# A change to a kernel

A Trainium2 kernel in Tile for eight cores. Each change is traced through the code before it is run; then its result is given, and at the end why.

## The inputs

From the reference program:

~~~python
kernel_name = 'mk_adaln_d1_jaxref_r2_a84835'
~~~

The reference program's inputs, by name, type and shape, before any split over the cores:

~~~text
L0_attn_x: bfloat16 [4, 2048, 512]
L0_attn_W_kv_down: bfloat16 [512, 128]
L0_attn_W_k_up: bfloat16 [128, 512]
L0_attn_W_v_up: bfloat16 [128, 512]
L0_attn_W_q: bfloat16 [512, 512]
L0_attn_W_q_rope: bfloat16 [512, 32]
L0_attn_W_k_rope: bfloat16 [128, 32]
L0_attn_W_o: bfloat16 [512, 512]
L0_ffn_W_r: bfloat16 [512, 512]
L0_ffn_W_k: bfloat16 [512, 512]
L0_ffn_W_v: bfloat16 [512, 512]
L0_ffn_mu_r: bfloat16 [512]
L0_ffn_mu_k: bfloat16 [512]
L0_c: bfloat16 [4, 512]
L0_wmod: bfloat16 [512, 3072]
~~~

## The kernel

This version passes the check below.

~~~python
import numpy as np
import concourse.bass as bass
from concourse import mybir
F32 = mybir.dt.float32
BF16 = mybir.dt.bfloat16
ACT = mybir.ActivationFunctionType
OP = mybir.AluOpType
T = 2048
D = 512
NH = 16
def input_shard_spec():
    return {
        "L0_attn_x": (("core_a", "core_b"), None, None),
        "L0_c": (("core_a", "core_b"), None),
    }
def _tables():
    inv = 1.0 / 10000.0 ** (np.arange(0, 32, 2, dtype=np.float32) / 32)
    fr = np.outer(np.arange(T, dtype=np.float32), inv.astype(np.float32)).astype(np.float32)
    cos, sin = np.cos(fr).T, np.sin(fr).T
    cs = np.concatenate([cos, cos, -sin, sin], axis=0).astype(np.float32)
    sel = np.zeros((2, 128, 2), np.float32)
    sel[0, :, 0] = 1.0
    sel[1, :, 1] = 1.0
    return np.ascontiguousarray(cs), sel
def kernel(tc, ins, outs):
    nc = tc.nc
    out = outs[0]
    x_d = ins["L0_attn_x"]
    cs_np, sel_np = _tables()
    cs_d = nc.inline_tensor(cs_np, name="rope_cs")
    sel_d = nc.inline_tensor(sel_np, name="half_sel")
    pid = nc.partition_id()
    half = pid % 2
    peer = pid + 1 - 2 * half
    offs = [512 * half, 512 * (3 - half), 512 * (1 - half), 1024 * (1 - half)]
    from contextlib import ExitStack
    with ExitStack() as st:
        E = st.enter_context
        cst = E(tc.tile_pool(name="cst", bufs=1))
        tmp = E(tc.tile_pool(name="tmp", bufs=2))
        ptp = E(tc.tile_pool(name="ptp", bufs=4))
        post = E(tc.tile_pool(name="post", bufs=1))
        ps_s = E(tc.tile_pool(name="ps_s", bufs=2, space=bass.MemoryType.PSUM))
        ps_a = E(tc.tile_pool(name="ps_a", bufs=1, space=bass.MemoryType.PSUM))
        ps_m = E(tc.tile_pool(name="ps_m", bufs=2, space=bass.MemoryType.PSUM))
        dr = E(tc.tile_pool(name="dr", bufs=1, space=bass.MemoryType.DRAM))
        cnt = [0]
        def mtile(shape, dt=F32):
            cnt[0] += 1
            return ps_m.tile(shape, dt, tag="m", name=f"m{cnt[0]}")
        x_own = cst.tile([128, 8, D], BF16, name="x_own")
        tabs = {}
        sel = cst.tile([128, 2], F32, name="sel")
        def xsrc(j):
            return x_d[0, bass.ds(offs[j], 512), :].rearrange("(t p) d -> p t d", p=128)
        nc.sync.dma_start(out=x_own[:, 0:4, :], in_=xsrc(0))
        cT = cst.tile([128, 4], BF16, name="cT")
        nc.scalar.dma_start(out=cT[:], in_=ins["L0_c"][:, :].rearrange("o (k p) -> p (o k)", p=128))
        wm_v = ins["L0_wmod"][:, :].rearrange("(k p) n -> p k n", p=128)
        def load_w(name, key, cols, eng):
            t = cst.tile([128, 4, cols], BF16, name=name)
            eng.dma_start(out=t[:], in_=ins[key][:, :].rearrange("(k p) n -> p k n", p=128))
            return t
        wms = {}
        def load_wm(n, eng):
            wms[n] = tmp.tile([128, 4, 512], BF16, tag="ld", name=f"wm{n}", bufs=4)
            eng.dma_start(out=wms[n][:], in_=wm_v[:, :, 512 * n:512 * (n + 1)])
        load_wm(0, nc.scalar)
        load_wm(1, nc.scalar)
        wkvd = load_w("wkvd", "L0_attn_W_kv_down", 128, nc.sync)
        wku = cst.tile([128, 512], BF16, name="wku")
        nc.sync.dma_start(out=wku[:], in_=ins["L0_attn_W_k_up"][:, :])
        wvu = cst.tile([128, 512], BF16, name="wvu")
        nc.sync.dma_start(out=wvu[:], in_=ins["L0_attn_W_v_up"][:, :])
        wkr = cst.tile([128, 64], BF16, name="wkr")
        nc.sync.dma_start(out=wkr[:, 0:32], in_=ins["L0_attn_W_k_rope"][:, :])
        wqr = cst.tile([128, 4, 64], BF16, name="wqr")
        nc.sync.dma_start(out=wqr[:, :, 0:32], in_=ins["L0_attn_W_q_rope"][:, :].rearrange("(k p) n -> p k n", p=128))
        wq = load_w("wq", "L0_attn_W_q", 512, nc.sync)
        nc.sync.dma_start(out=sel[:], in_=sel_d[bass.ds(half, 1), :, :].rearrange("o p n -> p (o n)"))
        def load_tab(j):
            tabs[j] = tmp.tile([64, 512], F32, tag="tab", name=f"tab{j}")
            nc.sync.dma_start(out=tabs[j][:], in_=cs_d[:, bass.ds(offs[j], 512)])
        load_tab(0)
        load_tab(1)
        nc.sync.dma_start(out=x_own[:, 4:8, :], in_=xsrc(1))
        xt = {0: x_own[:, 0:4, :], 1: x_own[:, 4:8, :]}
        wo = load_w("wo", "L0_attn_W_o", 512, nc.sync)
        muk = cst.tile([128, 4], BF16, name="muk")
        mur = cst.tile([128, 4], BF16, name="mur")
        nc.sync.dma_start(out=muk[:], in_=ins["L0_ffn_mu_k"][:].rearrange("(k p) -> p k", p=128))
        nc.sync.dma_start(out=mur[:], in_=ins["L0_ffn_mu_r"][:].rearrange("(k p) -> p k", p=128))
        ident = cst.tile([128, 128], BF16, name="ident")
        nc.gpsimd.memset(ident[:], 0.0)
        nc.gpsimd.affine_select(out=ident[:], in_=ident[:], compare_op=OP.not_equal, fill=1.0, base=0, pattern=[[-1, 128]], channel_multiplier=1)
        mhalf = cst.tile([128, 8], F32, name="mhalf")
        nc.gpsimd.memset(mhalf[:], -0.5)
        nc.vector.tensor_copy(wkr[:, 32:48], wkr[:, 16:32])
        nc.vector.tensor_copy(wkr[:, 48:64], wkr[:, 0:16])
        nc.vector.tensor_copy(wqr[:, :, 32:48], wqr[:, :, 16:32])
        nc.vector.tensor_copy(wqr[:, :, 48:64], wqr[:, :, 0:16])
        cth = cst.tile([128, 4], F32, name="cth")
        nc.scalar.activation(cth[:], cT[:], ACT.Tanh, scale=0.5)
        sT = cst.tile([128, 4], BF16, name="sT")
        ch = cst.tile([128, 4], F32, name="ch")
        nc.vector.tensor_scalar(ch[:], cT[:], 0.5, None, OP.mult)
        nc.vector.scalar_tensor_tensor(sT[:], cth[:], 1.0, ch[:], OP.add, OP.mult)
        sTb = cst.tile([128, 4, 128], BF16, name="sTb")
        nc.vector.tensor_copy(sTb[:], sT[:].unsqueeze(2).broadcast_to([128, 4, 128]))
        mods = cst.tile([128, 16], F32, name="mods")
        def colmods(n, dst0, plus):
            p = mtile([128, 4])
            for j in range(4):
                for k in range(4):
                    nc.tensor.matmul(p[:, j:j + 1], wms[n][:, k, 128 * j:128 * (j + 1)], sT[:, k:k + 1], start=(k == 0), stop=(k == 3))
            nc.vector.tensor_scalar(mods[:, dst0:dst0 + 4], p[:], plus, None, OP.add)
        wz = ptp.tile([128, 512], BF16, tag="pt", name="wz")
        nc.vector.memset(wz[:], 0.0)
        wp = mtile([128, 512])
        for _ in range(20):
            nc.tensor.matmul(wp[:], wz[:, 0:128], wz[:], start=True, stop=True)
        colmods(0, 0, 0.0)
        colmods(1, 4, 1.0)
        gab = cst.tile([128, D], BF16, name="gab")
        gbb = cst.tile([128, D], BF16, name="gbb")
        wop = wo
        def gate_row(n, dst, k2):
            p = mtile([128, D])
            for k in range(4):
                nc.tensor.matmul(p[:], sTb[:, k, :], wms[n][:, k, :], start=(k == 0), stop=(k == 3))
            sg = post.tile([128, D], BF16, tag="d", name=f"sg{n}", bufs=2)
            nc.vector.tensor_scalar(sg[:], p[:], 0.0, 2.0, OP.is_ge, OP.mult)
            nc.vector.tensor_scalar(sg[:], sg[:], -1.0, None, OP.add)
            ab = post.tile([128, D], F32, tag="u", name=f"ab{n}")
            nc.vector.tensor_tensor(ab[:], p[:], sg[:], OP.mult)
            yield
            nc.vector.tensor_scalar(ab[:], ab[:], 0.25, k2, OP.max, OP.mult)
            nc.vector.tensor_tensor(dst[:], ab[:], sg[:], OP.mult)
            yield
        wT = {}
        def ffn_weight(name, key):
            nat = tmp.tile([128, 4, D], BF16, tag="ld", name=f"nat_{name}", bufs=4)
            nc.sync.dma_start(out=nat[:], in_=ins[key][:, :].rearrange("(k p) n -> p k n", p=128))
            t = cst.tile([128, 4, D], BF16, name=f"wT_{name}")
            wT[name] = t
            def step(c):
                def f():
                    p = mtile([128, 4, 128], BF16)
                    for k in range(4):
                        nc.tensor.transpose(p[:, k, :], nat[:, k, 128 * c:128 * (c + 1)], ident[:])
                    if name == "v":
                        nc.vector.tensor_tensor(t[:, c, :], p[:].rearrange("p a b -> p (a b)"), gbb[:], OP.mult)
                    else:
                        nc.vector.tensor_copy(t[:, c, :], p[:].rearrange("p a b -> p (a b)"))
                return f
            return [step(c) for c in range(4)]
        kp = cst.tile([128, 8, T], BF16, name="kp")
        qp = cst.tile([128, 8, 1024], BF16, name="qp")
        qf = qp
        vp = cst.tile([128, 16, NH, 33], BF16, name="vp")
        nc.gpsimd.memset(vp[:, :, :, 32:33], 1.0)
        done = set()
        def need(*tags):
            while not all(t in done for t in tags):
                yield "W"
        def mark(tag):
            done.add(tag)
        ctx = [dict() for _ in range(4)]
        def evac(j, n, o, i):
            if j < 2 and n % 2 == 0:
                nc.scalar.copy(o, i)
            else:
                nc.vector.tensor_copy(o, i)
        def pro_h(j):
            x, cx = xt[j], ctx[j]
            mv = tmp.tile([128, 4, 2], F32, tag="mv", name=f"mv{j}")
            ve = tmp.tile([128, 4], F32, tag="ve", name=f"ve{j}")
            rs = tmp.tile([128, 4], F32, tag="rs", name=f"rs{j}")
            xn = tmp.tile([128, 4, D], BF16, tag="xn", name=f"xn{j}", bufs=1)
            for t in range(4):
                bs = tmp.tile([128, 6], F32, tag="bs", name=f"bs{j}_{t}")
                nc.vector.bn_stats(bs[:], x[:, t, :])
                nc.vector.bn_aggr(mv[:, t, :], bs[:])
                if t == 1 and j:
                    yield
            nc.vector.tensor_scalar(ve[:], mv[:, :, 1], 1e-5, None, OP.add)
            nc.gpsimd.tensor_tensor(rs[:], ve[:], mhalf[:, 0:4], OP.pow)
            yield
            for t in range(4):
                nc.vector.tensor_scalar(xn[:, t, :], x[:, t, :], mv[:, t, 0:1], rs[:, t:t + 1], OP.subtract, OP.mult)
            yield
            hT = tmp.tile([128, 4, 512], BF16, tag="hT", name=f"hT{j}")
            cx["hT"] = hT
            for c in range(4):
                p = mtile([128, 4, 128], BF16)
                for t in range(4):
                    nc.tensor.transpose(p[:, t, :], xn[:, t, 128 * c:128 * (c + 1)], ident[:])
                o = hT[:, c, :]
                i = p[:].rearrange("p a b -> p (a b)")
                if c % 2 == 0:
                    nc.scalar.activation(o, i, ACT.Identity, bias=mods[:, c:c + 1], scale=mods[:, 4 + c:5 + c])
                else:
                    nc.vector.tensor_scalar(o, i, mods[:, 4 + c:5 + c], mods[:, c:c + 1], OP.mult, OP.add)
                yield
            p = mtile([128, 512])
            for c in range(4):
                nc.tensor.matmul(p[:], wkvd[:, c, :], hT[:, c, :], start=(c == 0), stop=(c == 3))
            ck = tmp.tile([128, 512], BF16, tag="ck", name=f"ck{j}")
            nc.vector.tensor_copy(ck[:], p[:])
            cx["ck"] = ck
            mark(("ck", j))
            yield
            mark(("cks", j))
            incs[f"ck{j}"] = cc.remote_dma_broadcast_einops(gck[j], ck[:], remote_sem=cc.sems[10 + j], repeat="R p f -> S R p f")
        def pro_recv():
            for j in range(2):
                cc.wait_inc(cc.sems[10 + j], incs[f"ck{j}"], acquire=[gck[j]])
            for j, sl in ((3, 1 - half), (2, 0)):
                if j == 3:
                    load_tab(3)
                ck = tmp.tile([128, 512], BF16, tag="cko", name=f"ck{j}")
                src = gck_t[bass.ds(sl, 1), :, :, :] if j == 3 else gck_t[0:1, :, :, :]
                src = src.rearrange("a (b h) p f -> a b h p f", h=2)[:, bass.ds(pid // 2, 1), bass.ds(1 - half, 1)]
                nc.sync.dma_start(out=ck[:], in_=src.rearrange("a b h p f -> p (a b h f)"))
                ctx[j]["ck"] = ck
        def rope(which, j):
            cx, c0 = ctx[j], 512 * j
            p = mtile([128, 512])
            if which == "k":
                nc.tensor.matmul(p[0:64, :], wkr[:], cx["ck"][:], start=True, stop=True)
            else:
                for c in range(4):
                    nc.tensor.matmul(p[0:64, :], wqr[:, c, :], cx["hT"][:, c, :], start=(c == 0), stop=(c == 3))
            t1 = tmp.tile([32, 512], F32, tag="t1", name=f"t1{which}{j}", bufs=1)
            t2 = tmp.tile([32, 512], F32, tag="t2", name=f"t2{which}{j}", bufs=1)
            nc.vector.tensor_tensor(t1[:], p[0:32, :], tabs[j][0:32, :], OP.mult)
            nc.vector.tensor_tensor(t2[:], p[32:64, :], tabs[j][32:64, :], OP.mult)
            r = tmp.tile([32, 512], BF16, tag="rp", name=f"rp{which}{j}")
            nc.vector.tensor_tensor(r[:], t1[:], t2[:], OP.add)
            dst = kp if which == "k" else qp
            for a in (32, 96):
                nc.sync.dma_start(out=dst[a:a + 32, :, c0:c0 + 512], in_=r[:].unsqueeze(1).broadcast_to([32, 8, 512]))
        def up(which, j):
            cx, c0 = ctx[j], 512 * j
            u = tmp.tile([128, 4, 512], BF16, tag="up", name=f"up{which}{j}")
            for m in range(4):
                p = mtile([128, 512])
                if which == "k":
                    nc.tensor.matmul(p[:], wku[:, 128 * m:128 * (m + 1)], cx["ck"][:], start=True, stop=True)
                else:
                    for c in range(4):
                        nc.tensor.matmul(p[:], wq[:, c, 128 * m:128 * (m + 1)], cx["hT"][:, c, :], start=(c == 0), stop=(c == 3))
                evac(j, m, u[:, m, :], p[:])
                if m < 3:
                    yield
            dst = kp if which == "k" else qp
            for a in range(4):
                lo = 64 * (a % 2)
                nc.sync.dma_start(out=dst[lo:lo + 32, (a // 2)::2, c0:c0 + 512], in_=u[32 * a:32 * (a + 1), :, :])
            yield
        def pro_k(j):
            rope("k", j)
            yield
            yield from up("k", j)
        def pro_q(j):
            rope("q", j)
            yield
            yield from up("q", j)
        def pro_v(j):
            for t in range(4):
                p = mtile([128, 512])
                nc.tensor.matmul(p[:], ctx[j]["ck"][:, 128 * t:128 * (t + 1)], wvu[:], start=True, stop=True)
                evac(j, t, vp[:, 4 * j + t, :, 0:32], p[:].rearrange("p (h d) -> p h d", d=32))
                yield
        def s_qf(p):
            def f():
                t = tmp.tile([128, 512], BF16, tag="qft", name=f"qft{p}", bufs=1)
                nc.vector.tensor_scalar(t[:], qp[:, p, 512:1024], sel[:, 0:1], None, OP.mult)
                u = tmp.tile([128, 512], BF16, tag="qfu", name=f"qfu{p}", bufs=1)
                nc.vector.tensor_scalar(u[:], qp[:, p, 0:512], sel[:, 1:2], None, OP.mult)
                nc.vector.tensor_tensor(qf[:, p, 0:512], t[:], u[:], OP.add)
            return f
        olow = [cst.tile([128, NH, 33], F32, name=f"olow{i}") for i in range(4)]
        ohx = [cst.tile([128, NH, 33], F32, name=f"ohx{i}") for i in range(4)]
        def segment(kind, i, on_start=None, on_end=None):
            def setup():
                if on_start:
                    on_start()
                if kind == "L":
                    return qp[:, :, 128 * i:128 * (i + 1)]
                if kind == "F":
                    return qf[:, :, 128 * i:128 * (i + 1)]
                return qp[:, :, 512 + 128 * i:512 + 128 * (i + 1)]
            if kind == "L":
                kts, diag = [i] + list(range(i)), i
            elif kind == "F":
                kts, diag = [12, 13, 14, 15], -1
            else:
                kts, diag = [4 + i] + list(range(4, 4 + i)) + [0, 1, 2, 3, 8, 9, 10, 11], 4 + i
            blocks = [(p, kt) for p in range(8) for kt in kts]
            c = {"acc": None, "q": None}
            out_groups = []
            for g0 in range(0, len(blocks), 4):
                out_groups.append(group(kind, i, g0, blocks, diag, c, setup, on_end))
            return out_groups
        def group(kind, i, g0, blocks, diag, c, setup, on_end):
            grp = blocks[g0:g0 + 4]
            st = {}
            def score():
                if g0 == 0:
                    c["q"] = setup()
                q = c["q"]
                s = ps_s.tile([128, 2, 512], F32, tag="s", name=f"s{kind}{i}_{g0}")
                for b, (p, kt) in enumerate(grp):
                    for h in range(2):
                        nc.tensor.matmul(
                            s[:, h, 128 * b:128 * (b + 1)],
                            kp[64 * h:64 * (h + 1), p, 128 * kt:128 * (kt + 1)],
                            q[64 * h:64 * (h + 1), p, :],
                            start=True, stop=True,
                        )
                pt = ptp.tile([128, 2, 512], BF16, tag="pt", name=f"pt{kind}{i}_{g0}")
                nc.scalar.activation(pt[:], s[:], ACT.Exp, scale=0.125)
                for b, (p, kt) in enumerate(grp):
                    if kt == diag:
                        a = pt[:, :, 128 * b:128 * (b + 1)]
                        nc.gpsimd.affine_select(out=a, in_=a, compare_op=OP.is_ge, fill=0.0, base=0, pattern=[[0, 2], [1, 128]], channel_multiplier=-1)
                st["pt"] = pt
            def pv():
                pt = st["pt"]
                total = 4 * (len(blocks) // 8) * 2
                for b, (p, kt) in enumerate(grp):
                    n = g0 + b
                    part = p // 4
                    if n % (len(blocks) // 2) == 0:
                        c["acc"] = [ps_a.tile([128, 512], F32, tag=f"acc{r}", name=f"acc{kind}{i}_{part}_{r}") for r in range(2)]
                        c["n"] = 0
                    acc = c["acc"]
                    for h in range(2):
                        hd = 2 * p + h
                        for r in range(2):
                            nc.tensor.matmul(
                                acc[r][:, 33 * (hd - 8 * part):33 * (hd - 8 * part + 1)],
                                pt[64 * r:64 * (r + 1), h, 128 * b:128 * (b + 1)], vp[64 * r:64 * (r + 1), kt, hd, :],
                                start=(c["n"] == 0), stop=(c["n"] == total - 1), skip_group_check=True,
                            )
                        c["n"] += 1
                    if c["n"] == total:
                        finish_half(kind, i, part, acc)
                if g0 + 4 >= len(blocks) and on_end:
                    on_end()
            return score, pv
        def finish_half(kind, i, part, acc):
            a0, a1 = (acc[r][:, 0:264].rearrange("p (h d) -> p h d", d=33) for r in range(2))
            lo, hx = olow[i][:, 8 * part:8 * part + 8, :], ohx[i][:, 8 * part:8 * part + 8, :]
            if kind == "L":
                nc.vector.tensor_copy(lo, a0)
                nc.vector.tensor_tensor(lo, a1, lo, OP.add)
            elif kind == "F":
                nc.vector.tensor_copy(hx, a0)
                nc.vector.tensor_tensor(hx, a1, hx, OP.add)
                nc.vector.scalar_tensor_tensor(lo, hx, sel[:, 1:2], lo, OP.mult, OP.add)
            else:
                nc.vector.scalar_tensor_tensor(hx, hx, sel[:, 0:1], a0, OP.mult, OP.add)
                nc.vector.tensor_tensor(hx, a1, hx, OP.add)
        h2 = [cst.tile([128, 4, 513], BF16, name=f"h2_{s}") for s in range(2)]
        x2s = [x_own[:, r, :] for r in range(8)]
        def post_attn(hi, i, tail=False):
            o = ohx[i] if hi else olow[i]
            r = 4 * hi + i
            c = {}
            rc = post.tile([128, NH, 1], F32, tag="rc", name=f"rc{r}")
            nc.vector.reciprocal(rc[:], o[:, :, 32:33])
            an = post.tile([128, NH, 32], BF16, tag="an", bufs=2, name=f"an{r}")
            (nc.vector if tail else nc.gpsimd).tensor_tensor(an[:], o[:, :, 0:32], rc[:].broadcast_to([128, NH, 32]), OP.mult)
            yield
            p = mtile([128, 4, 128], BF16)
            anf = an[:].rearrange("p h d -> p (h d)")
            for k in range(4):
                nc.tensor.transpose(p[:, k, :], anf[:, 128 * k:128 * (k + 1)], ident[:])
            aT = post.tile([128, 4, 128], BF16, tag="aT", bufs=2, name=f"aT{r}")
            nc.vector.tensor_copy(aT[:], p[:])
            yield
            p = mtile([128, D])
            for k in range(4):
                nc.tensor.matmul(p[:], aT[:, k, :], wop[:, k, :], start=(k == 0), stop=(k == 3))
            x2 = x2s[r]
            nc.vector.tensor_tensor(x2, p[:], x2, OP.add)
            bs = post.tile([128, 6], F32, tag="bs2", bufs=2, name=f"bs2{r}")
            nc.vector.bn_stats(bs[:], x2)
            mv = post.tile([128, 2], F32, tag="mv2", bufs=3, name=f"mv2{r}")
            nc.vector.bn_aggr(mv[:], bs[:])
            ve = post.tile([128, 1], F32, tag="ve2", bufs=2, name=f"ve2{r}")
            nc.vector.tensor_scalar(ve[:], mv[:, 1:2], 1e-5, None, OP.add)
            rs = post.tile([128, 1], F32, tag="rs2", bufs=3, name=f"rs2{r}")
            nc.gpsimd.tensor_tensor(rs[:], ve[:], mhalf[:, 0:1], OP.pow)
            yield
            xn = post.tile([128, D], BF16, tag="xn2", bufs=2, name=f"xn2{r}")
            nc.vector.tensor_scalar(xn[:], x2, mv[:, 0:1], rs[:], OP.subtract, OP.mult)
            yield
            p = mtile([128, 4, 128], BF16)
            for k in range(4):
                nc.tensor.transpose(p[:, k, :], xn[:, 128 * k:128 * (k + 1)], ident[:])
            for k in range(4):
                nc.vector.tensor_scalar(h2[hi][:, k, 1 + 128 * i:1 + 128 * (i + 1)], p[:, k, :], mods[:, 12 + k:13 + k], mods[:, 8 + k:9 + k], OP.mult, OP.add)
            mark(("a", hi, i))
            yield
        gath = [dr.tile([8, 128, D], BF16, name=f"gath{r}") for r in range(8)]
        def post_ffn(hi, i):
            r = 4 * hi + i
            c = {}
            cur = h2[hi][:, :, 1 + 128 * i:1 + 128 * (i + 1)]
            prv = h2[hi][:, :, 128 * i:128 * (i + 1)]
            yield from need(("a", hi, i), ("a", hi, i - 1) if i else ("halo", hi))
            d = post.tile([128, 4, 128], BF16, tag="d", bufs=2, name=f"d{r}")
            nc.gpsimd.tensor_tensor(d[:], cur, prv, OP.subtract)
            yield
            for nm, mu in (("k", muf[:, 0:4]), ("r", muf[:, 4:8])):
                xk = post.tile([128, 4, 128], BF16, tag="x" + nm, bufs=2, name=f"x{nm}{r}")
                for k in range(4):
                    nc.vector.scalar_tensor_tensor(xk[:, k, :], d[:, k, :], mu[:, k:k + 1], prv[:, k, :], OP.mult, OP.add)
                c[nm] = xk
                yield
            p = mtile([128, 4, 128])
            for m in range(4):
                for k in range(4):
                    nc.tensor.matmul(p[:, m, :], wT["k"][:, k, 128 * m:128 * (m + 1)], c["k"][:, k, :], start=(k == 0), stop=(k == 3))
            yield
            rl = post.tile([128, 4, 128], BF16, tag="rl", name=f"rl{r}")
            nc.scalar.activation(rl[:], p[:], ACT.Relu)
            ka = post.tile([128, 4, 128], BF16, tag="ka", bufs=2, name=f"ka{r}")
            nc.vector.tensor_tensor(ka[:], rl[:], rl[:], OP.mult)
            yield
            p = mtile([128, D])
            for k in range(4):
                nc.tensor.matmul(p[:], c["r"][:, k, :], wT["r"][:, k, :], start=(k == 0), stop=(k == 3))
            yield
            th = post.tile([128, D], BF16, tag="th", bufs=2, name=f"th{r}")
            nc.scalar.activation(th[:], p[:], ACT.Tanh, scale=0.5)
            yield
            p = mtile([128, D])
            for k in range(4):
                nc.tensor.matmul(p[:], ka[:, k, :], wT["v"][:, k, :], start=(k == 0), stop=(k == 3))
            u = post.tile([128, D], F32, tag="u", name=f"u{r}")
            nc.vector.scalar_tensor_tensor(u[:], th[:], 1.0, p[:], OP.add, OP.mult)
            ob = post.tile([128, D], BF16, tag="ob", name=f"ob{r}", bufs=3)
            nc.vector.tensor_tensor(ob[:], u[:], x2s[r], OP.add)
            yield
            send(r, ob)
            mark(("s", r))
        gck_t = dr.tile([2, 8, 128, 512], BF16, name="gck")
        gck = [gck_t[0], gck_t[1]]
        halo_l = cst.tile([128, 8, 4], BF16, name="halo_l")
        halo_h = cst.tile([128, 8, 4], BF16, name="halo_h")
        cc = E(tc.collective(replica_groups=[list(range(8))], shared_outs=[g[:] for g in gath] + [halo_l[:], halo_h[:], gck_t[:]], sems=12))
        incs = {}
        def send(r, ob):
            incs[r] = cc.remote_dma_broadcast_einops(gath[r][:], ob[:], remote_sem=cc.sems[r], repeat="R p f -> S R p f")
        def store(hi, i):
            def f():
                r = 4 * hi + i
                cc.wait_inc(cc.sems[r], incs[r], acquire=[gath[r][:]])
                g = gath[r][:].rearrange("(b h) p f -> h b p f", h=2)
                for hf in range(2):
                    t0 = (512 * (3 - hf) if hi else 512 * hf) + 128 * i
                    nc.sync.dma_start(out=out[:, t0:t0 + 128, :], in_=g[hf])
            return f
        muf = cst.tile([128, 8], F32, name="muf")
        nc.vector.tensor_copy(muf[:, 0:4], muk[:])
        nc.vector.tensor_copy(muf[:, 4:8], mur[:])
        def run(*gens):
            for g in gens:
                for _ in g:
                    pass
        run(pro_h(0), pro_k(0), pro_q(0), pro_v(0))
        for n in (2, 3, 4, 5):
            load_wm(n, nc.sync)
        def g_mods():
            yield from gate_row(2, gab, 1.0)
            mark("mk")
            for k in range(4):
                nc.vector.tensor_tensor(wo[:, k, :], wo[:, k, :], gab[:], OP.mult)
                if k % 2:
                    yield
            colmods(3, 8, 0.0)
            mark("mr")
            yield
            colmods(4, 12, 1.0)
            yield
            yield from gate_row(5, gbb, 0.5)
            mark("mv")
        hsem = {}
        def halo(hi):
            yield from need(("a", hi, 3))
            hs = post.tile([128, 4], BF16, tag="hs", name=f"hs{hi}")
            nc.vector.tensor_copy(hs[:].unsqueeze(2), h2[hi][:, :, 512:513])
            yield
            hb = (halo_l, halo_h)[hi]
            n = cc.remote_dma_broadcast_einops(hb[:], hs[:], remote_sem=cc.sems[8 + hi], repeat="R p c -> S p R c")
            for _ in range(8):
                yield
            cc.wait_inc(cc.sems[8 + hi], n, acquire=[hb[:]])
            pr = post.tile([128, 4], BF16, tag="pr", name=f"pr{hi}")
            nc.sync.dma_start(out=pr[:], in_=hb[:].rearrange("p (b h) c -> p b h c", h=2)[:, bass.ds(pid // 2, 1), bass.ds(1 - half, 1), :].rearrange("p b h c -> p (b h c)"))
            for _ in range(5):
                yield
            col = h2[hi][:, :, 0:1]
            if hi == 0:
                nc.vector.tensor_scalar(col, pr[:].unsqueeze(2), sel[:, 1:2], None, OP.mult)
            else:
                t = post.tile([128, 4, 1], F32, tag="prt", name="prt")
                nc.vector.tensor_scalar(t[:], pr[:].unsqueeze(2), sel[:, 0:1], None, OP.mult)
                nc.vector.scalar_tensor_tensor(col, h2[0][:, :, 512:513], sel[:, 1:2], t[:], OP.mult, OP.add)
            mark(("halo", hi))
            yield
        def stores(hi, i):
            yield from need(("s", 4 * hi + i))
            for _ in range(10):
                yield
            store(hi, i)()
            yield
        active, waiting = [], []
        WIDTH = [4]
        def add(*gens):
            waiting.extend(gens)
        def seq(*parts):
            for p in parts:
                if callable(p):
                    p()
                    yield
                elif isinstance(p, int):
                    for _ in range(p):
                        yield
                else:
                    yield from p
        def stage():
            for _ in range(64):
                while len(active) < WIDTH[0] and waiting:
                    active.append(waiting.pop(0))
                if not active:
                    return False
                g = active.pop(0)
                try:
                    r = next(g)
                except StopIteration:
                    continue
                active.append(g)
                if r != "W":
                    return True
            return False
        def drain():
            while stage():
                pass
            assert not active and not waiting
        def steps(fs):
            for f in fs:
                f()
                yield
        def ffn_w(name, key):
            yield from need("m" + name)
            yield from steps(ffn_weight(name, key))
        def f_start():
            drain()
            for p in range(8):
                s_qf(p)()
            load_tab(2)
            add(up("k", 1), pro_v(1), pro_k(2), pro_v(2))
            add(g_mods())
            for nm, key in (("k", "L0_ffn_W_k"), ("r", "L0_ffn_W_r"), ("v", "L0_ffn_W_v")):
                add(ffn_w(nm, key))
        def low_done():
            add(post_attn(0, 3), post_attn(0, 0), halo(0), post_attn(0, 1), post_attn(0, 2))
            add(post_ffn(0, 1), post_ffn(0, 2), post_ffn(0, 0), post_ffn(0, 3))
            add(*[stores(0, i) for i in (1, 2, 0, 3)])
        def h3_done():
            add(post_attn(1, 3), halo(1))
        def h0_done():
            add(post_attn(1, 0), post_ffn(1, 0), stores(1, 0))
        def h1_done():
            add(post_attn(1, 1), post_ffn(1, 1), stores(1, 1))
        groups = []
        for i in (3, 0, 1, 2):
            groups += segment("L", i)
        for i in (3, 0, 1, 2):
            groups += segment("F", i, on_start=f_start if i == 3 else None, on_end=low_done if i == 2 else None)
        hend = {3: h3_done, 0: h0_done, 1: h1_done}
        for i in (3, 0, 1, 2):
            groups += segment("H", i, on_start=drain if i == 3 else None, on_end=hend.get(i))
        add(pro_h(1))
        add(seq(need(("ck", 1)), lambda: rope("k", 1), pro_q(1)))
        add(seq(need(("cks", 1)), 6, pro_recv, 2, pro_k(3), pro_v(3)))
        DEPTH = 2
        E(tc.manual_schedule(engines={mybir.EngineType.PE, mybir.EngineType.Activation, mybir.EngineType.DVE, mybir.EngineType.Pool, mybir.EngineType.SP}))
        credit = 0.0
        for n, (score, pv) in enumerate(groups):
            score()
            credit += 2 if n < 20 or n >= 52 else 1.5
            while credit >= 1:
                stage()
                credit -= 1
            if n >= DEPTH:
                groups[n - DEPTH][1]()
        for n in range(len(groups) - DEPTH, len(groups)):
            groups[n][1]()
        add(post_attn(1, 2, True))
        drain()
        add(post_ffn(1, 2), post_ffn(1, 3))
        drain()
        for i in range(2, 4):
            store(1, i)()
~~~

## The check

Each version is built for the chip and then run in the instruction-level simulator with its race detector on. The run must end, and the outputs must be finite and agree with the reference within bounds. A version can fail by a data race, a semaphore race, a deadlock, NaN or inf, wrong values, a read of memory that it has not written, or a refusal by the build. The simulator fills memory that was never written with NaN and refuses most reads of bytes that still belong to an earlier tile. Tile gives a tile its slot at its first write; tiles of one tag take their slots in the order in which the code first writes them, while other ready work may be reordered; a deadlock over slots is found when the kernel is built.

## Change 1, to the kernel above

~~~diff
--- before.py
+++ after.py
@@ -45,6 +45,13 @@
         ps_m = E(tc.tile_pool(name="ps_m", bufs=2, space=bass.MemoryType.PSUM))
         dr = E(tc.tile_pool(name="dr", bufs=1, space=bass.MemoryType.DRAM))
         cnt = [0]
+        pe_cols = [0]
+        def mm(o, l, r, **kw):
+            pe_cols[0] += r.shape[-1]
+            nc.tensor.matmul(o, l, r, **kw)
+        def tr(o, i):
+            pe_cols[0] += 128
+            nc.tensor.transpose(o, i, ident[:])
         def mtile(shape, dt=F32):
             cnt[0] += 1
             return ps_m.tile(shape, dt, tag="m", name=f"m{cnt[0]}")
@@ -53,7 +60,8 @@
         sel = cst.tile([128, 2], F32, name="sel")
         def xsrc(j):
             return x_d[0, bass.ds(offs[j], 512), :].rearrange("(t p) d -> p t d", p=128)
-        nc.sync.dma_start(out=x_own[:, 0:4, :], in_=xsrc(0))
+        for e, t in ((nc.sync, 0), (nc.scalar, 2)):
+            e.dma_start(out=x_own[:, t:t + 2, :], in_=x_d[0, bass.ds(offs[0] + 128 * t, 256), :].rearrange("(t p) d -> p t d", p=128))
         cT = cst.tile([128, 4], BF16, name="cT")
         nc.scalar.dma_start(out=cT[:], in_=ins["L0_c"][:, :].rearrange("o (k p) -> p (o k)", p=128))
         wm_v = ins["L0_wmod"][:, :].rearrange("(k p) n -> p k n", p=128)
@@ -112,12 +120,12 @@
             p = mtile([128, 4])
             for j in range(4):
                 for k in range(4):
-                    nc.tensor.matmul(p[:, j:j + 1], wms[n][:, k, 128 * j:128 * (j + 1)], sT[:, k:k + 1], start=(k == 0), stop=(k == 3))
+                    mm(p[:, j:j + 1], wms[n][:, k, 128 * j:128 * (j + 1)], sT[:, k:k + 1], start=(k == 0), stop=(k == 3))
             nc.vector.tensor_scalar(mods[:, dst0:dst0 + 4], p[:], plus, None, OP.add)
         wz = ptp.tile([128, 512], BF16, tag="pt", name="wz")
         nc.vector.memset(wz[:], 0.0)
         wp = mtile([128, 512])
-        for _ in range(20):
+        for _ in range(24):
             nc.tensor.matmul(wp[:], wz[:, 0:128], wz[:], start=True, stop=True)
         colmods(0, 0, 0.0)
         colmods(1, 4, 1.0)
@@ -127,7 +135,7 @@
         def gate_row(n, dst, k2):
             p = mtile([128, D])
             for k in range(4):
-                nc.tensor.matmul(p[:], sTb[:, k, :], wms[n][:, k, :], start=(k == 0), stop=(k == 3))
+                mm(p[:], sTb[:, k, :], wms[n][:, k, :], start=(k == 0), stop=(k == 3))
             sg = post.tile([128, D], BF16, tag="d", name=f"sg{n}", bufs=2)
             nc.vector.tensor_scalar(sg[:], p[:], 0.0, 2.0, OP.is_ge, OP.mult)
             nc.vector.tensor_scalar(sg[:], sg[:], -1.0, None, OP.add)
@@ -147,7 +155,7 @@
                 def f():
                     p = mtile([128, 4, 128], BF16)
                     for k in range(4):
-                        nc.tensor.transpose(p[:, k, :], nat[:, k, 128 * c:128 * (c + 1)], ident[:])
+                        tr(p[:, k, :], nat[:, k, 128 * c:128 * (c + 1)])
                     if name == "v":
                         nc.vector.tensor_tensor(t[:, c, :], p[:].rearrange("p a b -> p (a b)"), gbb[:], OP.mult)
                     else:
@@ -185,7 +193,7 @@
                     yield
             nc.vector.tensor_scalar(ve[:], mv[:, :, 1], 1e-5, None, OP.add)
             nc.gpsimd.tensor_tensor(rs[:], ve[:], mhalf[:, 0:4], OP.pow)
-            yield
+            yield 2
             for t in range(4):
                 nc.vector.tensor_scalar(xn[:, t, :], x[:, t, :], mv[:, t, 0:1], rs[:, t:t + 1], OP.subtract, OP.mult)
             yield
@@ -194,7 +202,7 @@
             for c in range(4):
                 p = mtile([128, 4, 128], BF16)
                 for t in range(4):
-                    nc.tensor.transpose(p[:, t, :], xn[:, t, 128 * c:128 * (c + 1)], ident[:])
+                    tr(p[:, t, :], xn[:, t, 128 * c:128 * (c + 1)])
                 o = hT[:, c, :]
                 i = p[:].rearrange("p a b -> p (a b)")
                 if c % 2 == 0:
@@ -204,14 +212,17 @@
                 yield
             p = mtile([128, 512])
             for c in range(4):
-                nc.tensor.matmul(p[:], wkvd[:, c, :], hT[:, c, :], start=(c == 0), stop=(c == 3))
+                mm(p[:], wkvd[:, c, :], hT[:, c, :], start=(c == 0), stop=(c == 3))
             ck = tmp.tile([128, 512], BF16, tag="ck", name=f"ck{j}")
             nc.vector.tensor_copy(ck[:], p[:])
             cx["ck"] = ck
             mark(("ck", j))
             yield
+            if j:
+                send_ck(j)
+        def send_ck(j):
             mark(("cks", j))
-            incs[f"ck{j}"] = cc.remote_dma_broadcast_einops(gck[j], ck[:], remote_sem=cc.sems[10 + j], repeat="R p f -> S R p f")
+            incs[f"ck{j}"] = cc.remote_dma_broadcast_einops(gck[j], ctx[j]["ck"][:], remote_sem=cc.sems[10 + j], repeat="R p f -> S R p f")
         def pro_recv():
             for j in range(2):
                 cc.wait_inc(cc.sems[10 + j], incs[f"ck{j}"], acquire=[gck[j]])
@@ -227,10 +238,10 @@
             cx, c0 = ctx[j], 512 * j
             p = mtile([128, 512])
             if which == "k":
-                nc.tensor.matmul(p[0:64, :], wkr[:], cx["ck"][:], start=True, stop=True)
+                mm(p[0:64, :], wkr[:], cx["ck"][:], start=True, stop=True)
             else:
                 for c in range(4):
-                    nc.tensor.matmul(p[0:64, :], wqr[:, c, :], cx["hT"][:, c, :], start=(c == 0), stop=(c == 3))
+                    mm(p[0:64, :], wqr[:, c, :], cx["hT"][:, c, :], start=(c == 0), stop=(c == 3))
             t1 = tmp.tile([32, 512], F32, tag="t1", name=f"t1{which}{j}", bufs=1)
             t2 = tmp.tile([32, 512], F32, tag="t2", name=f"t2{which}{j}", bufs=1)
             nc.vector.tensor_tensor(t1[:], p[0:32, :], tabs[j][0:32, :], OP.mult)
@@ -246,10 +257,10 @@
             for m in range(4):
                 p = mtile([128, 512])
                 if which == "k":
-                    nc.tensor.matmul(p[:], wku[:, 128 * m:128 * (m + 1)], cx["ck"][:], start=True, stop=True)
+                    mm(p[:], wku[:, 128 * m:128 * (m + 1)], cx["ck"][:], start=True, stop=True)
                 else:
                     for c in range(4):
-                        nc.tensor.matmul(p[:], wq[:, c, 128 * m:128 * (m + 1)], cx["hT"][:, c, :], start=(c == 0), stop=(c == 3))
+                        mm(p[:], wq[:, c, 128 * m:128 * (m + 1)], cx["hT"][:, c, :], start=(c == 0), stop=(c == 3))
                 evac(j, m, u[:, m, :], p[:])
                 if m < 3:
                     yield
@@ -269,7 +280,7 @@
         def pro_v(j):
             for t in range(4):
                 p = mtile([128, 512])
-                nc.tensor.matmul(p[:], ctx[j]["ck"][:, 128 * t:128 * (t + 1)], wvu[:], start=True, stop=True)
+                mm(p[:], ctx[j]["ck"][:, 128 * t:128 * (t + 1)], wvu[:], start=True, stop=True)
                 evac(j, t, vp[:, 4 * j + t, :, 0:32], p[:].rearrange("p (h d) -> p h d", d=32))
                 yield
         def s_qf(p):
@@ -309,6 +320,8 @@
             def score():
                 if g0 == 0:
                     c["q"] = setup()
+                if kind == "F" and i == 3 and g0 // 4 + 2 < 8:
+                    s_qf(g0 // 4 + 2)()
                 q = c["q"]
                 s = ps_s.tile([128, 2, 512], F32, tag="s", name=f"s{kind}{i}_{g0}")
                 for b, (p, kt) in enumerate(grp):
@@ -373,17 +386,17 @@
             nc.vector.reciprocal(rc[:], o[:, :, 32:33])
             an = post.tile([128, NH, 32], BF16, tag="an", bufs=2, name=f"an{r}")
             (nc.vector if tail else nc.gpsimd).tensor_tensor(an[:], o[:, :, 0:32], rc[:].broadcast_to([128, NH, 32]), OP.mult)
-            yield
+            yield 2
             p = mtile([128, 4, 128], BF16)
             anf = an[:].rearrange("p h d -> p (h d)")
             for k in range(4):
-                nc.tensor.transpose(p[:, k, :], anf[:, 128 * k:128 * (k + 1)], ident[:])
+                tr(p[:, k, :], anf[:, 128 * k:128 * (k + 1)])
             aT = post.tile([128, 4, 128], BF16, tag="aT", bufs=2, name=f"aT{r}")
             nc.vector.tensor_copy(aT[:], p[:])
             yield
             p = mtile([128, D])
             for k in range(4):
-                nc.tensor.matmul(p[:], aT[:, k, :], wop[:, k, :], start=(k == 0), stop=(k == 3))
+                mm(p[:], aT[:, k, :], wop[:, k, :], start=(k == 0), stop=(k == 3))
             x2 = x2s[r]
             nc.vector.tensor_tensor(x2, p[:], x2, OP.add)
             bs = post.tile([128, 6], F32, tag="bs2", bufs=2, name=f"bs2{r}")
@@ -394,13 +407,13 @@
             nc.vector.tensor_scalar(ve[:], mv[:, 1:2], 1e-5, None, OP.add)
             rs = post.tile([128, 1], F32, tag="rs2", bufs=3, name=f"rs2{r}")
             nc.gpsimd.tensor_tensor(rs[:], ve[:], mhalf[:, 0:1], OP.pow)
-            yield
+            yield 2
             xn = post.tile([128, D], BF16, tag="xn2", bufs=2, name=f"xn2{r}")
             nc.vector.tensor_scalar(xn[:], x2, mv[:, 0:1], rs[:], OP.subtract, OP.mult)
             yield
             p = mtile([128, 4, 128], BF16)
             for k in range(4):
-                nc.tensor.transpose(p[:, k, :], xn[:, 128 * k:128 * (k + 1)], ident[:])
+                tr(p[:, k, :], xn[:, 128 * k:128 * (k + 1)])
             for k in range(4):
                 nc.vector.tensor_scalar(h2[hi][:, k, 1 + 128 * i:1 + 128 * (i + 1)], p[:, k, :], mods[:, 12 + k:13 + k], mods[:, 8 + k:9 + k], OP.mult, OP.add)
             mark(("a", hi, i))
@@ -424,7 +437,7 @@
             p = mtile([128, 4, 128])
             for m in range(4):
                 for k in range(4):
-                    nc.tensor.matmul(p[:, m, :], wT["k"][:, k, 128 * m:128 * (m + 1)], c["k"][:, k, :], start=(k == 0), stop=(k == 3))
+                    mm(p[:, m, :], wT["k"][:, k, 128 * m:128 * (m + 1)], c["k"][:, k, :], start=(k == 0), stop=(k == 3))
             yield
             rl = post.tile([128, 4, 128], BF16, tag="rl", name=f"rl{r}")
             nc.scalar.activation(rl[:], p[:], ACT.Relu)
@@ -433,14 +446,14 @@
             yield
             p = mtile([128, D])
             for k in range(4):
-                nc.tensor.matmul(p[:], c["r"][:, k, :], wT["r"][:, k, :], start=(k == 0), stop=(k == 3))
+                mm(p[:], c["r"][:, k, :], wT["r"][:, k, :], start=(k == 0), stop=(k == 3))
             yield
             th = post.tile([128, D], BF16, tag="th", bufs=2, name=f"th{r}")
             nc.scalar.activation(th[:], p[:], ACT.Tanh, scale=0.5)
             yield
             p = mtile([128, D])
             for k in range(4):
-                nc.tensor.matmul(p[:], ka[:, k, :], wT["v"][:, k, :], start=(k == 0), stop=(k == 3))
+                mm(p[:], ka[:, k, :], wT["v"][:, k, :], start=(k == 0), stop=(k == 3))
             u = post.tile([128, D], F32, tag="u", name=f"u{r}")
             nc.vector.scalar_tensor_tensor(u[:], th[:], 1.0, p[:], OP.add, OP.mult)
             ob = post.tile([128, D], BF16, tag="ob", name=f"ob{r}", bufs=3)
@@ -473,8 +486,6 @@
                 for _ in g:
                     pass
         run(pro_h(0), pro_k(0), pro_q(0), pro_v(0))
-        for n in (2, 3, 4, 5):
-            load_wm(n, nc.sync)
         def g_mods():
             yield from gate_row(2, gab, 1.0)
             mark("mk")
@@ -497,13 +508,11 @@
             yield
             hb = (halo_l, halo_h)[hi]
             n = cc.remote_dma_broadcast_einops(hb[:], hs[:], remote_sem=cc.sems[8 + hi], repeat="R p c -> S p R c")
-            for _ in range(8):
-                yield
+            yield 8
             cc.wait_inc(cc.sems[8 + hi], n, acquire=[hb[:]])
             pr = post.tile([128, 4], BF16, tag="pr", name=f"pr{hi}")
             nc.sync.dma_start(out=pr[:], in_=hb[:].rearrange("p (b h) c -> p b h c", h=2)[:, bass.ds(pid // 2, 1), bass.ds(1 - half, 1), :].rearrange("p b h c -> p (b h c)"))
-            for _ in range(5):
-                yield
+            yield 4
             col = h2[hi][:, :, 0:1]
             if hi == 0:
                 nc.vector.tensor_scalar(col, pr[:].unsqueeze(2), sel[:, 1:2], None, OP.mult)
@@ -515,53 +524,75 @@
             yield
         def stores(hi, i):
             yield from need(("s", 4 * hi + i))
-            for _ in range(10):
-                yield
+            yield 10
             store(hi, i)()
             yield
         active, waiting = [], []
-        WIDTH = [4]
+        clock = [0]
+        LAG = [1]
+        light = []
         def add(*gens):
             waiting.extend(gens)
+        def add_light(*gens):
+            light.extend([g, 0] for g in gens)
         def seq(*parts):
             for p in parts:
                 if callable(p):
                     p()
                     yield
                 elif isinstance(p, int):
-                    for _ in range(p):
-                        yield
+                    yield p
                 else:
                     yield from p
+        def run_one(pool):
+            for _ in range(len(pool)):
+                e = pool.pop(0)
+                if e[1] > clock[0]:
+                    pool.append(e)
+                    continue
+                try:
+                    r = next(e[0])
+                except StopIteration:
+                    return run_one(pool) if pool is light else "again"
+                pool.append(e)
+                if r != "W":
+                    e[1] = clock[0] + (LAG[0] if r is None else r)
+                    return "ran"
+            return None
         def stage():
-            for _ in range(64):
-                while len(active) < WIDTH[0] and waiting:
-                    active.append(waiting.pop(0))
-                if not active:
+            if run_one(light):
+                return True
+            while True:
+                while len(active) < 2 and waiting:
+                    active.append([waiting.pop(0), 0])
+                r = run_one(active)
+                if r == "ran":
+                    return True
+                if r is None:
                     return False
-                g = active.pop(0)
-                try:
-                    r = next(g)
-                except StopIteration:
-                    continue
-                active.append(g)
-                if r != "W":
-                    return True
-            return False
-        def drain():
-            while stage():
-                pass
-            assert not active and not waiting
+        def drain(lag=None):
+            keep, LAG[0] = LAG[0], lag or LAG[0]
+            idle = 0
+            while active or waiting or light:
+                if stage():
+                    idle = 0
+                else:
+                    clock[0] += 1
+                    idle += 1
+                    assert idle < 50
+            LAG[0] = keep
         def steps(fs):
             for f in fs:
                 f()
                 yield
         def ffn_w(name, key):
             yield from need("m" + name)
-            yield from steps(ffn_weight(name, key))
+            fs = ffn_weight(name, key)
+            yield 4
+            yield from steps(fs)
         def f_start():
             drain()
-            for p in range(8):
+            for p in range(2):
                 s_qf(p)()
             load_tab(2)
             add(up("k", 1), pro_v(1), pro_k(2), pro_v(2))
@@ -569,15 +600,19 @@
             for nm, key in (("k", "L0_ffn_W_k"), ("r", "L0_ffn_W_r"), ("v", "L0_ffn_W_v")):
                 add(ffn_w(nm, key))
         def low_done():
-            add(post_attn(0, 3), post_attn(0, 0), halo(0), post_attn(0, 1), post_attn(0, 2))
+            add_light(halo(0))
+            add(post_attn(0, 3), post_attn(0, 0), post_attn(0, 1), post_attn(0, 2))
             add(post_ffn(0, 1), post_ffn(0, 2), post_ffn(0, 0), post_ffn(0, 3))
-            add(*[stores(0, i) for i in (1, 2, 0, 3)])
+            add_light(*[stores(0, i) for i in (1, 2, 0, 3)])
         def h3_done():
-            add(post_attn(1, 3), halo(1))
+            add_light(halo(1))
+            add(post_attn(1, 3))
         def h0_done():
-            add(post_attn(1, 0), post_ffn(1, 0), stores(1, 0))
+            add(post_attn(1, 0), post_ffn(1, 0))
+            add_light(stores(1, 0))
         def h1_done():
-            add(post_attn(1, 1), post_ffn(1, 1), stores(1, 1))
+            add(post_attn(1, 1), post_ffn(1, 1))
+            add_light(stores(1, 1))
         groups = []
         for i in (3, 0, 1, 2):
             groups += segment("L", i)
@@ -586,18 +621,25 @@
         hend = {3: h3_done, 0: h0_done, 1: h1_done}
         for i in (3, 0, 1, 2):
             groups += segment("H", i, on_start=drain if i == 3 else None, on_end=hend.get(i))
+        def late_loads():
+            for n in (2, 3, 4, 5):
+                load_wm(n, nc.sync)
         add(pro_h(1))
+        add_light(seq(3, lambda: send_ck(0), late_loads))
         add(seq(need(("ck", 1)), lambda: rope("k", 1), pro_q(1)))
-        add(seq(need(("cks", 1)), 6, pro_recv, 2, pro_k(3), pro_v(3)))
+        add(seq(need(("cks", 1), ("cks", 0)), 4, pro_recv, 2, pro_k(3), pro_v(3)))
         DEPTH = 2
         E(tc.manual_schedule(engines={mybir.EngineType.PE, mybir.EngineType.Activation, mybir.EngineType.DVE, mybir.EngineType.Pool, mybir.EngineType.SP}))
-        credit = 0.0
+        credit = 0
         for n, (score, pv) in enumerate(groups):
             score()
-            credit += 2 if n < 20 or n >= 52 else 1.5
-            while credit >= 1:
-                stage()
-                credit -= 1
+            clock[0] += 1
+            credit = min(credit + (1400 if n < 20 else 800 if n < 52 else 1100), 2000)
+            while credit > 0:
+                c0 = pe_cols[0]
+                if not stage():
+                    break
+                credit -= max(pe_cols[0] - c0, 150)
             if n >= DEPTH:
                 groups[n - DEPTH][1]()
         for n in range(len(groups) - DEPTH, len(groups)):
~~~

### Trace

**Step 1. The diff, in order.**
- `pe_cols`, `mm` and `tr` are added. They wrap matmul and transpose and count columns.
- The first x load is split: `x_own[:, 0:2]` on sync, `x_own[:, 2:4]` on scalar.
- Warm-up matmuls on `wp` go from 20 to 24.
- Several yields become `yield 2`, `yield 4`, `yield 8` or `yield 10`.
- The ck send moves to `send_ck`. It touches `gck[j]`, sems 10 and 11, and `incs`.
- `s_qf` is spread over the first F segment; it touches `qp`/`qf` and tags `qft` and `qfu`.
- Loads of wm2..wm5 (tag `ld`) move to `late_loads`.
- The pump is rewritten: two active generators, a `light` pool, `clock`, and a new `drain`.
- `ffn_w` loads, then waits four ticks. Halo and stores go to `light`. The main loop pays by columns.

**Step 2. Wrappers.** `mm` passes `o, l, r, **kw` unchanged and reads `r.shape[-1]`. All callers give access patterns with start and stop. `tr` uses `ident[:]`, bound before the first call in `run(pro_h(0), ...)`. Operands and banks are as before. The extra warm-up matmuls write the whole of `wp` with start and stop, and nothing reads `wp`.

**Step 3. The x load.** Is every byte of `x_own[:, 0:4]` written? For t=0, rows offs[0]..offs[0]+255 split as (2, 128) into slots 0 and 1. For t=2, rows offs[0]+256..+511 fill slots 2 and 3. The two are disjoint and together equal the old transfer. The scalar queue now evaluates an offset from `half`; plain DMAs from ACT are allowed by the Trainium skill's DMA page, and Bass lowers such expressions per engine. Tile orders bn_stats behind both.

**Step 4. The ck send.** `pro_h(0)` skips `if j:`, so the prologue sends nothing. Who sends ck0 before `incs["ck0"]` is read? The light sequence is `seq(3, lambda: send_ck(0), late_loads)`: at clock 1 it yields 3, at clock 4 it sends, and at clock 5 it loads. `pro_recv` stands behind `need(("cks", 1), ("cks", 0))`, and both marks are set inside `send_ck`, in the same step that assigns `incs`. So the key exists and the send precedes the wait in program order. `ctx[j]["ck"]` was set in `pro_h`. Tag `ck` has two slots and only ck0 and ck1, so neither is overwritten. Sems 10 and 11 stay separate per j, and all eight cores run the same order. A wait depends only on sends earlier in every core's program, which gives no cycle.

**Step 5. Late loads.** Is `wms[2]` present when `gate_row(2)` runs? `f_start` begins with `drain()`, whose loop runs `while active or waiting or light`, so `late_loads` has run before `add(g_mods())`. Slots of `ld`: wm0 to wm3 take four; wm4 and wm5 reuse those of wm0 and wm1, whose readers, `colmods(0)` and `colmods(1)`, lie in the prologue. nat_k follows "mk" (wm2 read), nat_r follows "mr" (wm3 read), and nat_v follows "mv" (wm4 and wm5 read). Each new write follows the emitted last read of an old tile, so no slot cycle forms. The four ticks in `ffn_w` fall between the load and the transposes, which Tile orders anyway.

**Step 6. The in-place q mix.** `qf = qp`, so `s_qf(p)` overwrites `qp[:, p, 0:512]`. Could a score read a row too early, or an L score too late? L contributes 8+2+4+6 = 20 groups, and all their scores are emitted before group 20. F with i=3 has blocks (p, 4 tiles), so group g0 holds only p = g0/4. At g0=0: s_qf(0), s_qf(1), then s_qf(2), before score p=0. At g0=12: s_qf(5), before p=3. At g0=20: s_qf(7). At 24 and 28 the test `g0 // 4 + 2 < 8` is false. Each row is mixed exactly once and two groups ahead. H reads columns 512 and up, which remain untouched, and those were drained from `pro_q(1)`. The single-slot `qft` and `qfu` are read within the same call.

**Step 7. The pump.** `run_one` pops each entry at most once per pass, skips entries whose time is ahead, and re-appends "W". A finished generator is dropped, in `active` giving "again" and a refill. An empty pool gives None, so `stage` returns False. In the main loop each success costs at least 150, so `while credit > 0` ends. Integers from `seq` and `yield 8` set `e[1]`; the largest is 10, below the limit of 50 in `drain`. The prologue's `run` ignores yielded values.

**Step 8. Can two active generators starve each other?** At first `pro_h(1)` and the q sequence are active; the first satisfies the second. Then the receive sequence waits on marks from a finished generator and from `light`. In `low_done` the four `post_attn` come first and have no `need`; `post_ffn(0, 0)` waits on `halo(0)`, which sits in `light` and cannot be crowded out. `post_ffn(1, 0)` waits on `halo(1)`, which needs only `post_attn(1, 3)`, queued earlier. `g_mods` precedes every `ffn_w`. At the tail, `post_attn(1, 2)` is drained before `post_ffn(1, 2)` and `post_ffn(1, 3)`. No closed waiting remains.

**Step 9. Tiles held across yields.** `post_ffn` holds one `m` bank over a yield; two actives hold at most two, and `m` has two. Light generators take no PSUM. Tags `an`, `aT`, `xn2`, `xk`, `xr`, `ka`, `th` and `d` have two slots for two generators. `up` has two as well. `u` is shared by gate_row and post_ffn, but the drain at H start separates them.

Tag `pr` has one slot: can the two halos overlap? Counting in ticks from `low_done`, `halo(0)` reads `pr` about 20 ticks later (6 for post_attn, then 1+8+4 and a little queueing). `h3_done` comes 24 groups after H starts, and `halo(1)` needs post_attn and eight more ticks before its `pr`. They do not overlap.

**Step 10. Tables and reads before writes.** tab3 takes tab0's slot, after rope k0 and q0. tab2 is loaded after `f_start`'s drain, past rope k1 and q1. F reads k-tiles 12..15, drained from `pro_k(3)` and `pro_v(3)`. H reads 8..11 and 4..7, drained by `on_start=drain`. `mods[8:16]`, `wo` scaled by `gab`, and `wT` are complete there too, while `low_done` fires two groups later. `halo(1)` reads `h2[0]` column 512, written by `post_attn(0, 3)`, far ahead in the queue. Stores wait on ("s", r), set after `send`, so `incs[r]` exists.

**Step 11. Weighing.** No fault is found. The riskiest new access is the in-place `s_qf` inside the F scores; `g0 // 4 + 2` closes it, since row p is mixed two groups before its first read and after every L score. The moved ck send comes next, closed by the need on both `cks` marks. A small doubt stays over the ACT-queue dynamic offset and unseen collective internals. The forecast is a pass.

Verdict before the run: it passes the check (chance of passing: 88 in 100).

### Result

The version passed the check.

## Why change 1 passed

A near version deadlocked:

~~~text
concourse.bass_interp.DeadlockException: Deadlock detected!
Tile aT1_2463 (needed by I-2464, InstTensorCopy from kernel.py::395) is waiting for a slot of tag 'aT' of pool 'post' (bufs=2); all of that tag's slots are held by aT0_2456, aT3_2449.
Tile m80_2527 (needed by I-2528, InstMatmult from kernel.py::51) is waiting for a slot of tag 'm' of pool 'ps_m' (bufs=2); all of that tag's slots are held by m78_2458, m79_2465.
If the tiles on a line above must be live at the same time, raise bufs= for their tag or give some of them another tag.
[cut]
~~~

From that version to this one (the hunks that bear on the fault; 4 others are left out):

~~~diff
--- before.py
+++ after.py
@@ -530,7 +530,10 @@
         active, waiting = [], []
         clock = [0]
-        LAG = [2]
+        LAG = [1]
+        light = []
         def add(*gens):
             waiting.extend(gens)
+        def add_light(*gens):
+            light.extend([g, 0] for g in gens)
         def seq(*parts):
             for p in parts:
@@ -542,29 +545,34 @@
                 else:
                     yield from p
-        def stage():
-            while len(active) < 6 and waiting:
-                active.append([waiting.pop(0), 0])
-            for _ in range(2 * len(active)):
-                if not active:
-                    break
-                e = active.pop(0)
+        def run_one(pool):
+            for _ in range(len(pool)):
+                e = pool.pop(0)
                 if e[1] > clock[0]:
-                    active.append(e)
+                    pool.append(e)
                     continue
                 try:
                     r = next(e[0])
                 except StopIteration:
-                    if waiting:
-                        active.append([waiting.pop(0), 0])
-                    continue
-                active.append(e)
+                    return run_one(pool) if pool is light else "again"
+                pool.append(e)
                 if r != "W":
                     e[1] = clock[0] + (LAG[0] if r is None else r)
+                    return "ran"
+            return None
+        def stage():
+            if run_one(light):
+                return True
+            while True:
+                while len(active) < 2 and waiting:
+                    active.append([waiting.pop(0), 0])
+                r = run_one(active)
+                if r == "ran":
                     return True
-            return False
+                if r is None:
+                    return False
         def drain(lag=None):
             keep, LAG[0] = LAG[0], lag or LAG[0]
             idle = 0
-            while active or waiting:
+            while active or waiting or light:
                 if stage():
                     idle = 0
@@ -593,13 +601,17 @@
                 add(ffn_w(nm, key))
         def low_done():
-            add(post_attn(0, 3), post_attn(0, 0), halo(0), post_attn(0, 1), post_attn(0, 2))
+            add_light(halo(0))
+            add(post_attn(0, 3), post_attn(0, 0), post_attn(0, 1), post_attn(0, 2))
             add(post_ffn(0, 1), post_ffn(0, 2), post_ffn(0, 0), post_ffn(0, 3))
-            add(*[stores(0, i) for i in (1, 2, 0, 3)])
+            add_light(*[stores(0, i) for i in (1, 2, 0, 3)])
         def h3_done():
-            add(post_attn(1, 3), halo(1))
+            add_light(halo(1))
+            add(post_attn(1, 3))
         def h0_done():
-            add(post_attn(1, 0), post_ffn(1, 0), stores(1, 0))
+            add(post_attn(1, 0), post_ffn(1, 0))
+            add_light(stores(1, 0))
         def h1_done():
-            add(post_attn(1, 1), post_ffn(1, 1), stores(1, 1))
+            add(post_attn(1, 1), post_ffn(1, 1))
+            add_light(stores(1, 1))
         groups = []
         for i in (3, 0, 1, 2):
~~~

The riskiest place is how many `post_attn` generators stand between writing `aT` and the `wop` matmul that reads it. That tag has two slots, and tag `m` has two.

Here `stage` keeps `while len(active) < 2 and waiting:`, and `halo` and `stores`, which take no PSUM, run from `light`. At most two `aT` tiles are then unread, and no `post_attn` holds an `m` tile over a yield.

The near version allowed six generators. `low_done` then put four `post_attn` (plus `halo(0)`) in rotation, so four transpose-and-copy steps were issued before the first `wop` matmul. The message shows the cycle: I-2464, the copy into aT1, waits for aT0 or aT3 to be freed; the reader of aT3 is likely I-2528, which needs m80, while m78 and m79 hold both slots. m78 is likely I-2464's own source and m79 the fourth generator's transposes.

The first kernel had `WIDTH = [4]`, but the waiting `halo(0)` took one place. Three `post_attn` could exceed `aT` while an `m` slot still came free, so the first matmul could go.

The rule is from the message and the manual engine order: a slot frees only after its tile's last access, here its last reader, and when all of a tag's slots are held, the reader of at least one holder must not itself wait, through its engine's order or through a slot of another tag, for the work that waits for a slot of that tag.

The trace in hindsight. The forecast was right. Step 9 decided it: two slots of `aT` and `m` for two active generators.

Step 6, "two groups ahead", and step 11, "two groups before its first read", are false for rows 0 and 1: `f_start` mixes them in group g0=0, so row 0 is read in that same group and row 1 in the next.

Step 9, "24 groups after H starts": H starts at n=52 and `h3_done` fires at n=77, 25 later. "eight more ticks" is 1+8 = 9.

Step 10, "`low_done` fires two groups later", is loose: it fires at n=53, one iteration after the drain at n=52, with the scores of groups 52 and 53 issued in between.

The doubts on the ACT-queue offset and collective internals were settled by this simulator pass only; the chip was not run.

To carry over. When a change alters how many generators rotate under a manual schedule, count the tiles of each tag written before their readers are issued, and test two tags together: an overrun of one can be harmless until the reader also needs a slot of another.
